# A change to a kernel

A Trainium2 kernel in raw Bass. Each change is traced through the code before it is run; then its result is given, and at the end why.

## The inputs

The reference program's inputs, by name, type and shape:

~~~text
x: float32 [2, 2048, 512]
cond_1024: float32 [2, 512]
itok_BxS_2_50255: int32 [2, 2048]
L0_cond_W: float32 [512, 1024]
L0_cond_b: float32 [512]
L0_cond_alpha: float32 [512]
L1_cond_time_maa_k: float32 [512]
L1_cond_time_maa_r: float32 [512]
L1_cond_w_recept: float32 [512, 512]
L1_cond_w_key: float32 [16, 512, 1024]
L1_cond_w_value: float32 [16, 1024, 512]
L2_cond_W_z: float32 [512, 512]
L2_cond_U_z: float32 [512, 512]
L2_cond_C_z: float32 [512, 512]
L2_cond_b_z: float32 [512]
L2_cond_W_r: float32 [512, 512]
L2_cond_U_r: float32 [512, 512]
L2_cond_C_r: float32 [512, 512]
L2_cond_b_r: float32 [512]
L2_cond_W: float32 [512, 512]
L2_cond_U: float32 [512, 512]
L2_cond_C: float32 [512, 512]
L2_cond_b: float32 [512]
L3_cond_base_layer: float32 [512, 512]
L3_cond_w1: float32 [512, 512]
L3_cond_b1: float32 [512]
L3_cond_w2: float32 [512, 8192]
L3_cond_b2: float32 [8192]
L3_cond_ln_g: float32 [512]
L3_cond_ln_b: float32 [512]
~~~

## The kernel

This version passes the check below. Parts that the changes do not touch are left out, as marked.

~~~python
import concourse.bass as bass
from concourse import mybir
from contextlib import ExitStack
F32 = mybir.dt.float32
BF16 = mybir.dt.bfloat16
I32 = mybir.dt.int32
ALU = mybir.AluOpType
ACT = mybir.ActivationFunctionType
AX_X = mybir.AxisListType.X
P = 128
B = 2
T = 2048
D = 512
NG = 4
KC = D // P
S = KC * B
TC = 256
NCH = T // TC
TOKC = TC * B
# ... lines 20 to 34 stand in the diff
LN_EPS = 1e-5
NPIECE = 2 * D * RANK // D
HASH = 5099 % E
def clear_semaphores(nc, sems):
    with nc.Block() as block:
        @block.vector
        def _(dve):
            for sem in sems:
                dve.sem_clear(sem)
def steps8(t, n):
    return t[:, n * S:(n + 1) * S]
def grouped(t):
    return t.rearrange("p (c b) -> p c b", b=B)
def turned(t):
    return t[:, 0:P].rearrange("p (c r) -> p c r", c=KC)[:, :, 0:B]
def wait_alone(k, engine, sem, value):
    engine.wait_ge(sem, value)
    engine.sem_inc(k.passed, 1)
def matvec(pe, bank, w, h):
    for k in range(KC):
        for j in range(NG):
            last = pe.matmul(bank[32 * j:32 * j + B, 0:P], h[:, k, :], w[:, k, j * P:(j + 1) * P],
# ... lines 57 to 64 left out
def conditioning(nc, k, dram):
    with ExitStack() as ctx:
        sb = lambda n, s, d=F32: ctx.enter_context(nc.sbuf_tensor(n, s, d))
        sem = lambda n: ctx.enter_context(nc.semaphore(n))
# ... lines 69 to 76 left out
        ones = sb("ones", [P, P])
        cen = sb("centred", [P, S])
        sq = sb("squares", [P, S])
# ... lines 80 to 82 left out
        hid = sb("hidden", [P, S])
        loads, loads2, low_loaded = sem("c_loads"), sem("c_base"), sem("c_low")
        w2_in = [sem("c_w2_even"), sem("c_w2_odd")]
        xw_ps, xw_ready = sem("c_xw_ps"), sem("c_xw_ready")
        xw_out = [sem("c_xw_out_even"), sem("c_xw_out_odd")]
        v, pes, acts, lowps, lowuse = sem("c_dve"), sem("c_pe"), sem("c_act"), sem("c_lowps"), sem("c_lowuse")
# ... lines 89 to 91 left out
        def _(sp):
# ... lines 93 to 98 left out
            with sp.Fori(0, NPIECE // 2) as i:
                for s in range(2):
                    sp.wait_ge(xw_ready, 2 * i + s + 1)
                    sp.dma_start(w2[:, s], dram["w2"][:, bass.ds(2 * i + s, 1)].rearrange("p o k n -> p (o k) n")).then_inc(w2_in[s], 16)
# ... lines 103 to 113 left out
        def _(dve):
            n = [0]
            def step(ins):
                n[0] += 1
                ins.then_inc(v, 1)
                dve.wait_ge(v, n[0])
# ... lines 120 to 145 left out
            with dve.Fori(0, NPIECE // 2) as i:
                for s in range(2):
                    dve.wait_ge(xw_ps, 2 * i + s + 3)
                    dve.wait_ge(xw_out[s], 16 * i + 16)
                    dve.tensor_tensor(xw[:, s], bank[6 + s][0:B, :], b2[:, s], ALU.add).then_inc(xw_ready, 1)
            dve.wait_ge(loads2, 16)
            for b in range(B):
                for c in range(KC):
                    dve.wait_ge(lowps, b * KC + c + 1)
                    dve.tensor_tensor(k.layer[:, b, c, :], base[:, c, :], bank[(b * KC + c) % 2][:, :], ALU.add).then_inc(lowuse, 1)
            dve.wait_ge(lowuse, B * KC)
        @block.scalar
        def _(act):
# ... lines 159 to 161 left out
            act.activation(hid[:], hp[:], ACT.Gelu).then_inc(acts, 1)
            act.sem_inc(xw_out[0], 16)
            act.sem_inc(xw_out[1], 16)
            with act.Fori(0, NPIECE // 2) as i:
                for s in range(2):
                    act.wait_ge(xw_ready, 2 * i + s + 3)
                    act.dma_start(dram["xw"][:, bass.ds(2 * i + s, 1), :].rearrange("b o n -> b (o n)"), xw[:, s]).then_inc(xw_out[s], 16)
        @block.tensor
        def _(pe):
            def over_features(out, lhs, rhs):
                for c in range(KC):
                    last = pe.matmul(out, lhs(c), rhs(c), start=(c == 0), stop=(c == KC - 1))
                return last
            pe.sem_inc(xw_ps, 2)
# ... lines 176 to 178 left out
            over_features(bank[0][:, 0:2], lambda c: ones[:], lambda c: cond[:, c, :]).then_inc(pes, 1)
            pe.wait_ge(v, 6)
            over_features(bank[1][:, 0:2], lambda c: ones[:], lambda c: grouped(sq[:])[:, c, :]).then_inc(pes, 1)
            for g in range(3):
                for o in range(KC):
                    last = over_features(bank[2 + g][:, o * B:(o + 1) * B], lambda c: cw[:, g, c, o, :], lambda c: cond[:, c, :])
                last.then_inc(pes, 1)
            pe.wait_ge(v, 14)
            for o in range(KC):
                last = over_features(bank[5][:, o * B:(o + 1) * B], lambda c: w1[:, c, o, :], lambda c: grouped(ae[:])[:, c, :])
            last.then_inc(pes, 1)
            pe.wait_ge(acts, 2)
            with pe.Fori(0, NPIECE // 2) as i:
                for s in range(2):
                    pe.wait_ge(w2_in[s], 32 * i + 32)
                    pe.wait_ge(xw_ready, 2 * i + s + 1)
                    over_features(bank[6 + s][0:B, :], lambda c: grouped(hid[:])[:, c, :], lambda c: w2[:, s, c, :]).then_inc(xw_ps, 1)
# ... lines 196 to 202 left out
def routing(nc, k, dram):
    with ExitStack() as ctx:
        sb = lambda n, s, d=F32: ctx.enter_context(nc.sbuf_tensor(n, s, d))
        sem = lambda n: ctx.enter_context(nc.semaphore(n))
        tok = sb("tok", [P, NT], I32)
        ei = sb("expert_i", [P, NT], I32)
        ef = sb("expert", [P, NT])
        iota_e = sb("iota_e", [P, E], I32)
        iota_n = sb("iota_n", [P, NT], I32)
        iota_ef = sb("iota_ef", [P, E])
        trash = sb("trash", [P, NT])
        hot = sb("one_hot", [P, NT, E])
        tot = sb("totals", [P, NT, E])
        run = [sb("run_a", [P, NT, E]), sb("run_b", [P, NT, E])]
        pos = sb("pos", [P, NT])
# ... lines 218 to 236 stand in the diff
            pool.iota(iota_n[:], pattern=[[P, NT]], base=E * CAP, channel_multiplier=1).then_inc(made, 1)
            pool.memset(upto[:], 1.0).then_inc(made, 1)
            pool.memset(k.ident[:], 0.0).then_inc(made, 1)
            pool.memset(ones[:], 1.0).then_inc(made, 1)
            pool.memset(zeros[:], 0.0).then_inc(made, 1)
            pool.wait_ge(made, 6)
            pool.affine_select(out=upto[:], in_=upto[:], pattern=[[1, P]], compare_op=ALU.is_ge, fill=0.0, base=0, channel_multiplier=-1).then_inc(made, 1)
            pool.affine_select(out=k.ident[:], in_=k.ident[:], pattern=[[-1, P]], compare_op=ALU.not_equal, fill=1.0, base=0, channel_multiplier=1).then_inc(made, 1)
        @block.vector
        def _(dve):
            n = [0]
            def step(ins):
                n[0] += 1
                ins.then_inc(v, 1)
                dve.wait_ge(v, n[0])
            dve.wait_ge(tok_in, 16)
            dve.wait_ge(made, 6)
            step(dve.tensor_scalar(ei[:], tok[:], E - 1, None, ALU.bitwise_and))
            step(dve.tensor_scalar(ei[:], ei[:], HASH, None, ALU.mult))
            step(dve.tensor_scalar(ei[:], ei[:], E - 1, None, ALU.bitwise_and))
            step(dve.tensor_copy(ef[:], ei[:]))
            step(dve.tensor_copy(iota_ef[:], iota_e[:]))
            step(dve.tensor_copy(trash[:], iota_n[:]))
            step(dve.tensor_tensor(hot[:], ef[:].unsqueeze(2).to_broadcast([P, NT, E]), iota_ef[:].unsqueeze(1).to_broadcast([P, NT, E]), ALU.is_equal))
            dve.wait_ge(counted, 1)
            step(dve.tensor_copy(tot[:].rearrange("p n e -> p (n e)"), k.banks[1][:, :]))
            step(dve.tensor_copy(run[0][:], tot[:]))
            a = 0
            d = 1
            while d < NT:
                step(dve.tensor_copy(run[1 - a][:, 0:d], run[a][:, 0:d]))
# ... lines 268 to 280 stand in the diff
            step(dve.tensor_copy(k.put[:], dif[:]))
            step(dve.tensor_scalar(slot[:], slot[:], -float(E * CAP), None, ALU.add))
# ... lines 283 to 288 stand in the diff
            pe.wait_ge(v, 7)
# ... lines 290 to 295 stand in the diff
    tag = k.next_run()
    with ExitStack() as ctx:
        sb = lambda n, s, d=F32: ctx.enter_context(nc.sbuf_tensor(n + tag, s, d))
        sems = []
        def sem(n):
            sems.append(ctx.enter_context(nc.semaphore(n + tag)))
            return sems[-1]
        loads, ready = sem("s_loads"), sem("s_ready")
        if with_l:
            wh = sb("l_wh", [P, KC, D])
            wz = sb("l_wz", [P, KC, KC, P])
            vecs = sb("l_b_alpha", [P, 2, KC])
            leak = sb("leak", [P, S])
# ... lines 309 to 311 left out
            warm = sb("warm", [P, D], BF16)
            tl = sb("l_t", [P, P])
            pl, gl, gx, hl, up = (sb(n, [P, S]) for n in ("l_pre", "l_gate", "l_gate_x", "l_h_leak", "l_update"))
            l_proj, l_projected, l_staged, l_ps, l_pre, l_gate, l_chain, l_h, l_added = (sem("l_" + n) for n in (
                "proj", "projected", "staged", "ps", "pre", "gate", "chain", "h", "added"))
            bl = k.banks[7]
        if with_g:
# ... lines 319 to 323 left out
            pz, pr, ph, gz, gr, gh, rh, zh, keep = (sb(n, [P, S]) for n in (
                "pre_z", "pre_r", "pre_h", "gate_z", "gate_r", "cand", "rh", "z_cand", "keep_h"))
            g_proj, g_projected, g_staged, g_added = (sem("g_" + n) for n in ("proj", "projected", "staged", "added"))
            r_ps, z_ps, h_ps, pre_r, pre_z, pre_h, r_gate, z_gate, cand, rh_ready, g_chain, g_h = (sem("g_" + n) for n in (
# ... lines 328 to 342 left out
        def _(pe):
            pe.wait_ge(loads, n_loads)
            pe.wait_ge(ready, 1)
            with pe.Fori(0, CM) as c:
                if with_l:
                    for o in range(KC):
                        if with_g:
                            pe.wait_ge(g_projected, c * (3 * KC) + KC)
                        for q in range(KC):
                            last = pe.matmul(k.banks[o][:, :], wz[:, q, o, :], chunk_steps(k.A, leaky * CM + c)[:, :, q, :],
                                             start=(q == 0), stop=(q == KC - 1))
                        last.then_inc(l_proj, 1)
                if with_g:
                    for g in range(3):
                        for o in range(KC):
# ... lines 358 to 360 left out
                            for q in range(KC):
                                last = pe.matmul(k.banks[o][:, :], wg[:, g, q, o, :], chunk_steps(k.A, gru * CM + c)[:, :, q, :],
# ... lines 363 to 381 left out
        def _(act):
# ... lines 383 to 386 left out
            with act.Fori(0, CM) as c:
# ... lines 388 to 394 left out
                if with_g:
                    act.wait_ge(g_added, c * (2 * NBLK) + 2)
                    for g in range(3):
                        for o in range(KC):
                            act.wait_ge(g_proj, c * (3 * KC) + g * KC + o + 1)
                            for b in range(B):
                                last = act.activation(xg[:, g].rearrange("p (t c b) -> p t c b", c=KC, b=B)[:, :, o, b],
# ... lines 402 to 424 left out
        def _(pool):
# ... lines 426 to 443 left out
            with pool.Fori(0, CM) as c:
# ... lines 445 to 454 left out
                with pool.Fori(0, NBLK - 1) as i:
                    for half, a, b in halves():
# ... lines 457 to 461 left out
                        if with_g:
                            pool.tensor_copy(g_ring[:, :, a:b], xg[:, :, bass.ds(ahead, HB * S)]).then_inc(g_staged, 1)
# ... lines 464 to 466 left out
        def _(dve):
            if with_l:
# ... lines 469 to 473 left out
                dve.sem_inc(l_h, 1)
            if with_g:
                for t in (bz, br, bh):
                    dve.memset(t[:, 0:P], 0.0)
                dve.sem_inc(g_h, 1)
# ... lines 479 to 485 left out
            def pre_activation(bank, t, x, out, ps, st, chain, links, done):
# ... lines 487 to 489 left out
                dve.tensor_tensor(grouped(out[:]), turned(t), grouped(x), ALU.add).then_inc(done, 1)
            with dve.Fori(0, CM) as c:
                with dve.Fori(0, NBLK) as i:
                    for u in range(U):
                        st = c * TC + i * U + u
                        if with_l:
# ... lines 496 to 498 left out
                            dve.tensor_tensor(hl[:], steps8(k.h_leaky, (u - 1) % U), leak[:], ALU.mult).then_inc(l_chain, 1)
# ... lines 500 to 505 left out
                        if with_l:
                            dve.wait_ge(l_gate, st + 1)
                            dve.tensor_tensor(gx[:], gl[:], steps8(x_ring, u), ALU.mult).then_inc(l_chain, 1)
                            dve.wait_ge(l_chain, 4 * st + 3)
                            dve.tensor_tensor(up[:], gx[:], hl[:], ALU.add).then_inc(l_chain, 1)
                        if with_g:
                            dve.wait_ge(r_gate, st + 1)
                            dve.tensor_tensor(rh[:], gr[:], h, ALU.mult).then_inc(rh_ready, 1)
                            pre_activation(bz, tz, steps8(g_ring[:, Z], u), pz, z_ps, st, g_chain, 5 * st + 2, pre_z)
                            dve.wait_ge(z_gate, st + 1)
                            dve.scalar_tensor_tensor(keep[:], gz[:], -1.0, h, ALU.add, ALU.mult).then_inc(g_chain, 1)
                            pre_activation(bh, th, steps8(g_ring[:, H], u), ph, h_ps, st, g_chain, 5 * st + 4, pre_h)
                            dve.wait_ge(cand, st + 1)
                            dve.tensor_tensor(zh[:], gz[:], gh[:], ALU.mult).then_inc(g_chain, 1)
                            dve.wait_ge(g_chain, 5 * st + 5)
                            if u % HB == 0:
                                dve.wait_ge(g_added, (c * NBLK + i) * 2 + u // HB + 1)
                            dve.tensor_tensor(steps8(k.h_gru, u), zh[:], keep[:], ALU.subtract).then_inc(g_h, 1)
    clear_semaphores(nc, sems)
def experts(nc, k, dram, m):
    tag = k.next_run()
    with ExitStack() as ctx:
        sb = lambda n, s, d=F32: ctx.enter_context(nc.sbuf_tensor(n + tag, s, d))
        sems = []
        def sem(n):
# ... lines 531 to 537 stand in the diff
            "maa_in", "shifted", "mixed", "rows_t", "rows_ready", "idx_ready", "scattered", "rows_free"))
        with ExitStack() as c1:
            dx = c1.enter_context(nc.sbuf_tensor("dx" + tag, [P, TC, KC, B], F32))
            xk = c1.enter_context(nc.sbuf_tensor("xk" + tag, [P, KC, B, TC], F32))
            rows = c1.enter_context(nc.sbuf_tensor("rows" + tag, [P, TPC, D], F32))
            put = [c1.enter_context(nc.sbuf_tensor(f"put{n}" + tag, [P, 1], I32)) for n in range(TPC)]
            block = c1.enter_context(nc.Block())
            @block.sync
            def _(sp):
                sp.dma_start(maa[:], dram["maa"]).then_inc(maa_in, 16)
                for s in range(2):
                    sp.dma_start(key[s][:], dram["w_key"][s]).then_inc(w_in[s], 16)
                    sp.dma_start(val[s][:], dram["w_value"][s]).then_inc(w_in[s], 16)
            @block.vector
            def _(dve):
                dve.wait_ge(maa_in, 16)
                dve.sem_inc(mixed, 1)
                with dve.Fori(0, CM) as c:
                    now = chunk_steps(k.A, m * CM + c)
                    dve.tensor_copy(k.before[:, bass.ds((m * CM + c + 1) * S, S)], k.A[:, bass.ds((m * CM + c + 1) * (TC * S), S)]).then_inc(shifted, 1)
                    minus_previous(dve, dx, k, now, m * CM + c).then_inc(shifted, 1)
                    dve.wait_ge(shifted, 2 * c + 2)
                    dve.wait_ge(rows_t, c * TPC + TPC)
                    for o in range(KC):
                        last = dve.scalar_tensor_tensor(xk[:, o].rearrange("p b t -> p t b"), dx[:, :, o, :], maa[:, 0, o:o + 1],
                                                 now[:, :, o, :], ALU.mult, ALU.add)
                    last.then_inc(mixed, 1)
                    dve.wait_ge(mixed, c + 2)
                    wait_alone(k, dve, rows_free, c + 1)
                    for n in range(TPC):
                        last = dve.tensor_copy(put[n][:], k.put[:, bass.ds((m * CM + c) * TH + (n // TH) * (NT // B) + n % TH, 1)])
                    last.then_inc(idx_ready, 1)
            @block.tensor
            def _(pe):
                pe.sem_inc(rows_t, TPC)
                with pe.Fori(0, CM) as c:
                    pe.wait_ge(mixed, c + 2)
                    for n in range(TPC):
                        pe.wait_ge(rows_ready, c * TPC + n + 1)
                        for o in range(KC):
                            last = pe.transpose(k.banks[n][:, o * P:(o + 1) * P], xk[:, o, n // TH, (n % TH) * P:(n % TH + 1) * P], k.ident[:])
                        last.then_inc(rows_t, 1)
            @block.scalar
            def _(act):
                act.sem_inc(rows_ready, TPC)
                with act.Fori(0, CM) as c:
                    act.wait_ge(rows_free, c + 1)
                    for n in range(TPC):
                        act.wait_ge(rows_t, c * TPC + n + 1 + TPC)
                        act.activation(rows[:, n, :], k.banks[n][:, :], ACT.Copy).then_inc(rows_ready, 1)
            @block.gpsimd
            def _(pool):
                pool.sem_inc(rows_free, 1)
                with pool.Fori(0, CM) as c:
                    pool.wait_ge(idx_ready, c + 1)
                    for n in range(TPC):
                        wait_alone(k, pool, rows_ready, c * TPC + n + 1 + TPC)
                        pool.indirect_dma_start(out=dram["expert_in"][:, :], out_offset=bass.IndirectOffsetOnAxis(ap=put[n][:, 0:1], axis=0),
                                                in_=rows[:, n, :], in_offset=None).then_inc(scattered, 16)
# ... lines 597 to 679 stand in the diff
    with ExitStack() as ctx:
        sb = lambda n, s, d=F32: ctx.enter_context(nc.sbuf_tensor(n + tag, s, d))
        sems = []
        def sem(n):
            sems.append(ctx.enter_context(nc.semaphore(n + tag)))
            return sems[-1]
        maa = sb("maa_again", [P, 2, KC])
        wr = sb("w_recept", [P, KC, KC, P])
        dx = sb("dxr", [P, TC, KC, B])
        xr = sb("xr", [P, KC, TOKC])
        r = sb("recept", [P, KC, TC, B])
        get = [sb(f"get{n}", [P, 1], I32) for n in range(TPC)]
        y = sb("y_rows", [P, TPC, D])
        ry = sb("r_times_y", [P, TPC, KC, P])
        loads, shifted, mixed, r_ps, r_ready, idx_ready, yt_ps, mulled, added = (sem("g_" + n) for n in (
            "loads", "shifted", "mixed", "r_ps", "r_ready", "idx_ready", "yt_ps", "mulled", "added"))
        gathered = [sem(f"g_gathered{n}") for n in range(TPC)]
        block = ctx.enter_context(nc.Block())
        @block.sync
        def _(sp):
            sp.dma_start(maa[:], dram["maa"]).then_inc(loads, 16)
            sp.dma_start(wr[:], dram["w_recept"]).then_inc(loads, 16)
        @block.vector
        def _(dve):
            dve.wait_ge(loads, 32)
            dve.sem_inc(mulled, TPC)
            with dve.Fori(0, CM) as i:
                now = chunk_steps(k.A, m * CM + i)
                wait_alone(k, dve, yt_ps, i * TPC + TPC)
                for n in range(TPC):
                    last = dve.tensor_copy(get[n][:], k.get[:, bass.ds((m * CM + i) * TH + (n // TH) * (NT // B) + n % TH, 1)])
                last.then_inc(idx_ready, 1)
                minus_previous(dve, dx, k, now, m * CM + i).then_inc(shifted, 1)
                dve.wait_ge(shifted, i + 1)
                dve.wait_ge(r_ps, i * KC + KC)
                for o in range(KC):
                    last = dve.scalar_tensor_tensor(xr[:, o].rearrange("p (t b) -> p t b", b=B), dx[:, :, o, :], maa[:, 1, o:o + 1],
                                                    now[:, :, o, :], ALU.mult, ALU.add)
                last.then_inc(mixed, 1)
                dve.wait_ge(r_ready, i * KC + 2 * KC)
                for n in range(TPC):
                    b, h = n // TH, n % TH
                    dve.wait_ge(yt_ps, i * TPC + n + 1 + TPC)
                    dve.tensor_tensor(ry[:, n], r[:, :, h * P:(h + 1) * P, b], k.banks[4 + n][:, :].rearrange("p (c t) -> p c t", c=KC), ALU.mult).then_inc(mulled, 1)
                    dve.wait_ge(mulled, i * TPC + n + 1 + TPC)
                    here = k.A[:, bass.ds(S + (m * CM + i) * (TC * S) + h * (P * S), P * S)].rearrange("p (t c b) -> p c t b", c=KC, b=B)[:, :, :, b]
                    dve.tensor_tensor(here, here, ry[:, n], ALU.add).then_inc(added, 1)
                dve.wait_ge(added, (i + 1) * TPC)
        @block.tensor
        def _(pe):
            pe.wait_ge(loads, 32)
            pe.sem_inc(yt_ps, TPC)
            pe.sem_inc(r_ps, KC)
            with pe.Fori(0, CM) as i:
                pe.wait_ge(mixed, i + 1)
                pe.wait_ge(r_ready, i * KC + KC)
                for o in range(KC):
                    for q in range(KC):
                        last = pe.matmul(k.banks[o][:, :], wr[:, q, o, :], xr[:, q, :], start=(q == 0), stop=(q == KC - 1))
                    last.then_inc(r_ps, 1)
                for n in range(TPC):
                    pe.wait_ge(gathered[n], 16 * i + 16)
                    pe.wait_ge(mulled, i * TPC + n + 1)
                    for o in range(KC):
                        last = pe.transpose(k.banks[4 + n][:, o * P:(o + 1) * P], y[:, n, o * P:(o + 1) * P], k.ident[:])
                    last.then_inc(yt_ps, 1)
        @block.scalar
        def _(act):
            act.sem_inc(r_ready, KC)
            with act.Fori(0, CM) as i:
                act.wait_ge(mulled, i * TPC + TPC)
                for o in range(KC):
                    act.wait_ge(r_ps, i * KC + o + 1 + KC)
                    act.activation(r[:, o].rearrange("p t b -> p (t b)"), k.banks[o][:, :], ACT.Sigmoid).then_inc(r_ready, 1)
        @block.gpsimd
        def _(pool):
            with pool.Fori(0, CM) as i:
                pool.wait_ge(idx_ready, i + 1)
                wait_alone(k, pool, yt_ps, i * TPC + TPC)
                for n in range(TPC):
                    pool.indirect_dma_start(out=y[:, n, :], out_offset=None, in_=dram["expert_out"][:, :],
                                            in_offset=bass.IndirectOffsetOnAxis(ap=get[n][:, 0:1], axis=0)).then_inc(gathered[n], 16)
    clear_semaphores(nc, sems)
def adapted_output(nc, k, dram, out):
    with ExitStack() as ctx:
        sem = lambda n: ctx.enter_context(nc.semaphore(n))
        o_sb = [ctx.enter_context(nc.sbuf_tensor(f"out_sb{s}", [P, TC * S], F32)) for s in range(2)]
        out_ps, out_ready = sem("o_ps"), sem("o_ready")
        stored = [sem("o_stored0"), sem("o_stored1")]
        block = ctx.enter_context(nc.Block())
        @block.tensor
        def _(pe):
            with pe.Fori(0, NCH) as c:
                for o in range(KC):
                    pe.wait_ge(out_ready, c * KC + o + 1)
                    for b in range(B):
                        for q in range(KC):
                            last = pe.matmul(k.banks[o][:, b * TC:(b + 1) * TC], k.layer[:, b, q, o * P:(o + 1) * P],
                                             chunk_steps(k.A, c)[:, :, q, b], start=(q == 0 and b == 0), stop=(q == KC - 1),
                                             skip_group_check=True)
                    last.then_inc(out_ps, 1)
        @block.vector
        def _(dve):
            dve.sem_inc(out_ready, KC)
            dve.sem_inc(stored[0], 16)
            dve.sem_inc(stored[1], 16)
            with dve.Fori(0, NCH // 2) as i:
                for s in range(2):
                    c = 2 * i + s
                    dve.wait_ge(stored[s], 16 * i + 16)
                    for o in range(KC):
                        dve.wait_ge(out_ps, c * KC + o + 1)
                        dve.scalar_tensor_tensor(o_sb[s][:].rearrange("p (t c b) -> p b t c", c=KC, b=B)[:, :, :, o],
                                                 chunk_steps(k.A, c)[:, :, o, :].rearrange("p t b -> p b t"), 2.0,
                                                 k.banks[o][:, :].rearrange("p (b t) -> p b t", b=B), ALU.mult, ALU.add).then_inc(out_ready, 1)
        @block.sync
        def _(sp):
            with sp.Fori(0, NCH // 2) as i:
                for s in range(2):
                    c = 2 * i + s
                    sp.wait_ge(out_ready, c * KC + 2 * KC)
                    sp.dma_start(out[:, bass.ds(c * (TC * S), TC * S)], o_sb[s][:]).then_inc(stored[s], 16)
# ... lines 802 to 808 left out
def cond_resid_program(nc, dram, out):
    dram["xw"] = nc.dram_tensor("adapter_rows", (B, NPIECE, D), F32, kind="Internal").ap()
    dram["expert_in"] = nc.dram_tensor("expert_in", (E * CAP + NTOK, D), F32, kind="Internal").ap()
    dram["expert_out"] = nc.dram_tensor("expert_out", (E * CAP + 1, D), F32, kind="Internal").ap()
    with ExitStack() as ctx:
        k = Kept()
        keep = lambda n, s, d=F32: ctx.enter_context(nc.sbuf_tensor(n, s, d))
        k.A = keep("acts", [P, (T + 1) * S])
        k.layer = keep("layer", [P, B, KC, D])
        k.vg = keep("gru_const", [P, 3, S])
        k.bgru = keep("gru_bias", [P, 3, KC])
        k.ident = keep("ident", [P, P])
        k.h_leaky = keep("h_leaky", [P, U * S])
        k.h_gru = keep("h_gru", [P, U * S])
# ... lines 823 to 828 stand in the diff
        conditioning(nc, k, dram)
        routing(nc, k, dram)
# ... lines 831 to 845 stand in the diff
    import numpy as np
    import concourse.bacc as bacc
    from concourse.bass_utils import run_bass_kernel_spmd
    def features_first(a, *axes):
        a = np.ascontiguousarray(a)
        for ax in sorted((x % a.ndim for x in axes), reverse=True):
            s = a.shape
            a = a.reshape(s[:ax] + (4, 4, 32) + s[ax + 1:])
            a = np.moveaxis(a, ax + 1, ax)
            a = a.reshape(s[:ax] + (4, 128) + s[ax + 1:])
        return a
    def moving(w):
        return np.ascontiguousarray(features_first(w, 0).transpose(1, 0, 2))
    def stationary(w):
        return np.ascontiguousarray(features_first(w, 0, 1).transpose(1, 0, 2, 3))
    def vector(v):
        return features_first(v, 0).T
# ... lines 863 to 869 stand in the diff
    b2 = a["L3_cond_b2"].reshape(2, 4, 4, 32, RANK).transpose(0, 4, 2, 1, 3).reshape(1, NPIECE * D)
    arrays = {
        "x": x.reshape(P, T * S),
        "cond": features_first(a["cond_1024"], 1).transpose(2, 1, 0).reshape(P, S),
        "tok": a["itok_BxS_2_50255"].reshape(NT, P).T,
        "wh": moving(w0[:, :D].T),
        "wz": stationary(w0[:, D:].T),
        "l0v": np.stack([vector(a["L0_cond_b"]), vector(a["L0_cond_alpha"])], 1),
        "maa": np.stack([vector(a["L1_cond_time_maa_k"]), vector(a["L1_cond_time_maa_r"])], 1),
        "w_recept": stationary(a["L1_cond_w_recept"].T),
        "w_key": wk,
        "w_value": wv,
        "ug": np.stack([moving(a["L2_cond_" + n]) for n in ("U_z", "U_r", "U")]),
# ... lines 883 to 885 left out
        "base": stationary(a["L3_cond_base_layer"]).reshape(P, KC, D),
        "w1": stationary(a["L3_cond_w1"]),
        "w2": w2,
        "b2": np.broadcast_to(b2, (B, NPIECE * D)),
# ... lines 890 to 893 left out
    dram = {n[3:]: nc.dram_tensor(n, v.shape, mybir.dt.from_np(v.dtype), kind="ExternalInput").ap() for n, v in arrays.items()}
# ... lines 895 to 898 left out
~~~

## The check

Each version is built for the chip and then run in the instruction-level simulator with its race detector on. The run must end, and the outputs must be finite and agree with the reference within bounds. A version can fail by a data race, a semaphore race, a deadlock, NaN or inf, wrong values, a read of memory that it has not written, or a refusal by the build. The simulator fills memory that was never written with NaN and refuses most reads of bytes that still belong to an earlier tile.

## Change 1, to the kernel above

~~~diff
--- before.py
+++ after.py
@@ -20,15 +20,17 @@
 U = 32
 HB = U // 2
 NBLK = TC // U
-NM = 2
+NM = 4
 CM = NCH // NM
 E = 16
 F = 1024
 FC = F // P
 CAP = B * T // E
-SC = CAP // P
+PASSES = CAP // P
+FH = F // 512
 NTOK = B * T
 NT = NTOK // P
+Q = NT // B // NM
 TPC = TOKC // P
 TH = TC // P
 RANK = 8
@@ -218,19 +220,24 @@
         keep = sb("keep", [P, NT])
         slot = sb("slot", [P, NT])
         dif = sb("dif", [P, NT])
+        rank = sb("rank", [P, NT])
+        late = sb("late", [P, NT])
+        pairs = sb("pairs_f", [1, 2 * NM])
         upto = sb("upto", [P, P])
         ones = sb("r_ones", [P, P])
         zeros = sb("r_zeros", [P, D])
-        tok_in, made, v, counted, zero_out = sem("r_tok"), sem("r_made"), sem("r_dve"), sem("r_counted"), sem("r_zero_out")
+        tok_in, made, v, counted, late_made, late_counted, zero_out = (sem("r_" + n) for n in (
+            "tok", "made", "dve", "counted", "late_made", "late_counted", "zero_out"))
         block = ctx.enter_context(nc.Block())
         @block.sync
         def _(sp):
             sp.dma_start(tok[:], dram["tok"]).then_inc(tok_in, 16)
             sp.wait_ge(made, 6)
-            for n in range(E * SC):
+            for n in range(E * PASSES):
                 sp.dma_start(dram["expert_in"][n * P:(n + 1) * P, :], zeros[:]).then_inc(zero_out, 16)
+                sp.dma_start(dram["expert_out"][n * P:(n + 1) * P, :], zeros[:]).then_inc(zero_out, 16)
             sp.dma_start(dram["expert_out"][E * CAP:E * CAP + 1, :], zeros[0:1, :]).then_inc(zero_out, 16)
-            sp.wait_ge(zero_out, 16 * (E * SC + 1))
+            sp.wait_ge(zero_out, 16 * (2 * E * PASSES + 1))
         @block.gpsimd
         def _(pool):
             pool.iota(iota_e[:], pattern=[[1, E]], base=0, channel_multiplier=0).then_inc(made, 1)
@@ -268,13 +275,35 @@
                 step(dve.tensor_tensor(run[1 - a][:, d:NT], run[a][:, d:NT], run[a][:, 0:NT - d], ALU.add))
                 a = 1 - a
                 d *= 2
-            step(dve.tensor_tensor(tot[:], run[a][:], tot[:], ALU.subtract))
-            step(dve.tensor_tensor(tot[:], tot[:], k.banks[0][:, :].rearrange("p (n e) -> p n e", e=E), ALU.add))
-            step(dve.tensor_tensor(tot[:], tot[:], hot[:], ALU.mult))
-            step(dve.tensor_reduce(pos[:], tot[:], AX_X, ALU.add))
+            within = k.banks[0][:, :].rearrange("p (n e) -> p n e", e=E)
+            def place(out, before):
+                step(dve.tensor_tensor(before[:], before[:], within, ALU.add))
+                step(dve.tensor_tensor(before[:], before[:], hot[:], ALU.mult))
+                step(dve.tensor_reduce(out[:], before[:], AX_X, ALU.add))
+            step(dve.tensor_tensor(run[a][:], run[a][:], tot[:], ALU.subtract))
+            place(pos, run[a])
             step(dve.tensor_scalar(keep[:], pos[:], float(CAP), None, ALU.is_le))
-            step(dve.tensor_scalar(slot[:], ef[:], float(CAP), -1.0, ALU.mult, ALU.add))
-            step(dve.tensor_tensor(slot[:], slot[:], pos[:], ALU.add))
+            tiles = lambda t: t[:].rearrange("p (g q) e -> p g q e", q=Q)
+            a = 0
+            d = 1
+            step(dve.tensor_copy(run[0][:], tot[:]))
+            while d < Q:
+                step(dve.tensor_copy(tiles(run[1 - a])[:, :, 0:d], tiles(run[a])[:, :, 0:d]))
+                step(dve.tensor_tensor(tiles(run[1 - a])[:, :, d:Q], tiles(run[a])[:, :, d:Q], tiles(run[a])[:, :, 0:Q - d], ALU.add))
+                a = 1 - a
+                d *= 2
+            for q in range(Q):
+                step(dve.tensor_tensor(tiles(run[1 - a])[:, NM:2 * NM, q], tiles(run[a])[:, NM:2 * NM, q], tiles(run[a])[:, 0:NM, Q - 1], ALU.add))
+            step(dve.tensor_copy(run[1 - a][:, 0:NT // B], run[a][:, 0:NT // B]))
+            a = 1 - a
+            step(dve.tensor_tensor(run[a][:], run[a][:], tot[:], ALU.subtract))
+            place(rank, run[a])
+            step(dve.tensor_scalar(late[:], rank[:], float(P), None, ALU.is_gt))
+            step(dve.tensor_scalar(slot[:], ef[:], float(P), -1.0, ALU.mult, ALU.add))
+            step(dve.tensor_tensor(slot[:], slot[:], rank[:], ALU.add))
+            step(dve.tensor_scalar(dif[:], late[:], float((E - 1) * P), None, ALU.mult))
+            step(dve.tensor_tensor(slot[:], slot[:], dif[:], ALU.add))
+            dve.tensor_tensor(late[:], late[:], keep[:], ALU.mult).then_inc(late_made, 1)
             step(dve.tensor_tensor(dif[:], slot[:], trash[:], ALU.subtract))
             step(dve.tensor_tensor(dif[:], dif[:], keep[:], ALU.mult))
             step(dve.tensor_tensor(dif[:], dif[:], trash[:], ALU.add))
@@ -283,6 +312,13 @@
             step(dve.tensor_tensor(slot[:], slot[:], keep[:], ALU.mult))
             step(dve.tensor_scalar(slot[:], slot[:], float(E * CAP), None, ALU.add))
             step(dve.tensor_copy(k.get[:], slot[:]))
+            dve.wait_ge(late_counted, 1)
+            step(dve.tensor_reduce(pairs[:].rearrange("p (b m) -> p b m", b=B),
+                                   k.banks[2][0:1, 0:NT].rearrange("p (b m q) -> p b m q", b=B, m=NM), AX_X, ALU.add))
+            step(dve.tensor_tensor(pairs[:, 0:NM], pairs[:, 0:NM], pairs[:, NM:2 * NM], ALU.add))
+            step(dve.tensor_scalar(pairs[:, 0:NM], pairs[:, 0:NM], 1.0, None, ALU.min))
+            step(dve.tensor_scalar(pairs[:, 0:NM], pairs[:, 0:NM], float(E // 2), float(E // 2), ALU.mult, ALU.add))
+            step(dve.tensor_copy(k.pairs[:], pairs[:, 0:NM]))
         @block.tensor
         def _(pe):
             pe.wait_ge(made, 8)
@@ -290,6 +326,8 @@
             flat = hot[:].rearrange("p n e -> p (n e)")
             pe.matmul(k.banks[0][:, :], upto[:], flat, start=True, stop=True)
             pe.matmul(k.banks[1][:, :], ones[:], flat, start=True, stop=True).then_inc(counted, 1)
+            pe.wait_ge(late_made, 1)
+            pe.matmul(k.banks[2][:, 0:NT], ones[:], late[:], start=True, stop=True).then_inc(late_counted, 1)
 def recurrences(nc, k, dram, leaky, gru):
     Z, R, H = range(3)
     with_l, with_g = leaky is not None, gru is not None
@@ -531,7 +569,7 @@
             sems.append(ctx.enter_context(nc.semaphore(n + tag)))
             return sems[-1]
         maa = sb("maa", [P, 2, KC])
-        key = [sb(f"w_key{s}", [P, KC, FC, P]) for s in range(2)]
+        key = [sb(f"w_key{s}", [P, KC, F]) for s in range(2)]
         val = [sb(f"w_value{s}", [P, FC, D]) for s in range(2)]
         w_in = [sem(f"m_w_in{s}") for s in range(2)]
         maa_in, shifted, mixed, rows_t, rows_ready, idx_ready, scattered, rows_free = (sem("m_" + n) for n in (
@@ -597,83 +635,99 @@
                     pool.wait_ge(scattered, 16 * TPC * (c + 1))
                     pool.sem_inc(rows_free, 1)
         with ExitStack() as c2:
-            xin = [c2.enter_context(nc.sbuf_tensor(f"xin{s}" + tag, [P, SC, D], F32)) for s in range(2)]
-            xt = c2.enter_context(nc.sbuf_tensor("xt" + tag, [P, KC, CAP], F32))
-            rel = [c2.enter_context(nc.sbuf_tensor(f"relu{s}" + tag, [P, CAP], F32)) for s in range(2)]
-            hid = c2.enter_context(nc.sbuf_tensor("hid" + tag, [P, FC, CAP], F32))
-            yo = c2.enter_context(nc.sbuf_tensor("yo" + tag, [P, SC, D], F32))
+            sb2 = lambda n, s: c2.enter_context(nc.sbuf_tensor(n + tag, s, F32))
+            xin = [sb2(f"xin{s}", [P, D]) for s in range(2)]
+            xt = sb2("xt", [P, KC, P])
+            rel = [sb2(f"relu{h}", [P, 512]) for h in range(FH)]
+            sq = [sb2(f"hidden_rows{h}", [P, 512]) for h in range(FH)]
+            hid = sb2("hidden", [P, FC, P])
+            yo = [sb2(f"yo{s}", [P, D]) for s in range(2)]
             x_in = [sem(f"m_x_in{s}") for s in range(2)]
-            turned_ps, xt_ready, key_ps, rel_ready, hid_ready, val_ps, yo_ready, y_out = (
+            y_out = [sem(f"m_y_out{s}") for s in range(2)]
+            x_ps, xt_ready, key_ps, rel_ready, sq_ready, hid_ps, hid_ready, val_ps, yo_ready = (
                 sem("m_" + n) for n in (
-                    "turned_ps", "xt_ready", "key_ps", "rel_ready", "hid_ready", "val_ps", "yo_ready", "y_out"))
+                    "x_ps", "xt_ready", "key_ps", "rel_ready", "sq_ready", "hid_ps", "hid_ready", "val_ps", "yo_ready"))
             block = c2.enter_context(nc.Block())
+            def pairs_of(engine):
+                return engine.value_load(k.pairs[0:1, bass.ds(m, 1)], min_val=E // 2, max_val=PASSES * E // 2)
+            def slots(name, item):
+                return dram[name][bass.ds(item * P, P), :]
             @block.sync
             def _(sp):
+                pairs = pairs_of(sp)
                 for s in range(2):
-                    sp.dma_start(xin[s][:], dram["expert_in"][s * CAP:(s + 1) * CAP, :].rearrange("(s p) d -> p s d", p=P)).then_inc(x_in[s], 16)
-                with sp.Fori(0, E // 2 - 1) as i:
+                    sp.dma_start(xin[s][:], slots("expert_in", s)).then_inc(x_in[s], 16)
+                with sp.Fori(0, pairs - 1) as i:
                     for s in range(2):
-                        sp.wait_ge(val_ps, (2 * i + s + 2) * SC)
-                        nxt = 2 * i + s + 2
-                        sp.dma_start(key[s][:], dram["w_key"][bass.ds(nxt, 1)].rearrange("e p a b c -> (e p) a b c")).then_inc(w_in[s], 16)
-                        sp.dma_start(val[s][:], dram["w_value"][bass.ds(nxt, 1)].rearrange("e p a b -> (e p) a b")).then_inc(w_in[s], 16)
-                        sp.dma_start(xin[s][:], dram["expert_in"][bass.ds(nxt * CAP, CAP), :].rearrange("(s p) d -> p s d", p=P)).then_inc(x_in[s], 16)
+                        item = 2 * i + s + 2
+                        sp.wait_ge(val_ps, 2 * i + s + 1)
+                        sp.dma_start(key[s][:], dram["w_key"][bass.ds(item % E, 1)].rearrange("e p a b -> (e p) a b")).then_inc(w_in[s], 16)
+                        sp.dma_start(val[s][:], dram["w_value"][bass.ds(item % E, 1)].rearrange("e p a b -> (e p) a b")).then_inc(w_in[s], 16)
+                        sp.dma_start(xin[s][:], slots("expert_in", item)).then_inc(x_in[s], 16)
             @block.tensor
             def _(pe):
-                pe.sem_inc(key_ps, FC)
-                pe.sem_inc(val_ps, SC)
-                with pe.Fori(0, E // 2) as i:
+                pairs = pairs_of(pe)
+                with pe.Fori(0, pairs) as i:
                     for s in range(2):
-                        e = 2 * i + s
+                        item = 2 * i + s
                         pe.wait_ge(x_in[s], 16 * i + 16)
-                        pe.wait_ge(xt_ready, e * SC + SC)
-                        for h in range(SC):
+                        for o in range(KC):
+                            last = pe.transpose(k.banks[0][:, o * P:(o + 1) * P], xin[s][:, o * P:(o + 1) * P], k.ident[:])
+                        last.then_inc(x_ps, 1)
+                        pe.wait_ge(w_in[s], 32 * i + 32)
+                        pe.wait_ge(xt_ready, item + 1)
+                        for h in range(FH):
+                            pe.wait_ge(rel_ready, item * FH + h + 1)
                             for o in range(KC):
-                                last = pe.transpose(k.banks[h][:, o * P:(o + 1) * P], xin[s][:, h, o * P:(o + 1) * P], k.ident[:])
-                            last.then_inc(turned_ps, 1)
-                        pe.wait_ge(w_in[s], 32 * i + 32)
-                        pe.wait_ge(xt_ready, e * SC + 2 * SC)
+                                last = pe.matmul(k.banks[1 + h][:, :], xt[:, o, :], key[s][:, o, h * 512:(h + 1) * 512], start=(o == 0), stop=(o == KC - 1))
+                            last.then_inc(key_ps, 1)
+                        for h in range(FH):
+                            pe.wait_ge(sq_ready, item * FH + h + 1)
+                            pe.wait_ge(hid_ready, item * FH + h + 1)
+                            for f in range(KC):
+                                last = pe.transpose(k.banks[3 + h][:, f * P:(f + 1) * P], sq[h][:, f * P:(f + 1) * P], k.ident[:])
+                            last.then_inc(hid_ps, 1)
+                        pe.wait_ge(yo_ready, item + 1)
                         for f in range(FC):
-                            pe.wait_ge(rel_ready, e * FC + f + 1)
-                            for o in range(KC):
-                                last = pe.matmul(k.banks[2 + f % 2][:, 0:CAP], key[s][:, o, f, :], xt[:, o, :], start=(o == 0), stop=(o == KC - 1))
-                            last.then_inc(key_ps, 1)
-                        pe.wait_ge(hid_ready, e * FC + FC + 2)
-                        pe.wait_ge(yo_ready, e * SC + SC)
-                        for h in range(SC):
-                            for f in range(FC):
-                                last = pe.matmul(k.banks[4 + h][:, :], hid[:, f, h * P:(h + 1) * P], val[s][:, f, :], start=(f == 0), stop=(f == FC - 1))
-                            last.then_inc(val_ps, 1)
+                            if f % KC == 0:
+                                pe.wait_ge(hid_ready, item * FH + f // KC + 1 + FH)
+                            last = pe.matmul(k.banks[5][:, :], hid[:, f, :], val[s][:, f, :], start=(f == 0), stop=(f == FC - 1))
+                        last.then_inc(val_ps, 1)
             @block.scalar
             def _(act):
-                act.sem_inc(rel_ready, 2)
-                with act.Fori(0, E) as e:
-                    for f in range(FC):
-                        act.wait_ge(key_ps, e * FC + f + 1 + FC)
-                        act.wait_ge(hid_ready, e * FC + f + 1)
-                        act.activation(rel[f % 2][:], k.banks[2 + f % 2][:, 0:CAP], ACT.Relu).then_inc(rel_ready, 1)
-                    act.wait_ge(yo_ready, e * SC + 2 * SC)
-                    act.dma_start(dram["expert_out"][bass.ds(e * CAP, CAP), :].rearrange("(s p) d -> p s d", p=P), yo[:]).then_inc(y_out, 16)
-                act.wait_ge(y_out, 16 * (E + 1))
+                pairs = pairs_of(act)
+                act.sem_inc(rel_ready, FH)
+                with act.Fori(0, pairs) as i:
+                    for s in range(2):
+                        item = 2 * i + s
+                        for h in range(FH):
+                            act.wait_ge(key_ps, item * FH + h + 1)
+                            act.activation(rel[h][:], k.banks[1 + h][:, :], ACT.Relu).then_inc(rel_ready, 1)
+                        act.wait_ge(yo_ready, item + 2)
+                        act.dma_start(slots("expert_out", item), yo[s][:]).then_inc(y_out[s], 16)
+                for s in range(2):
+                    wait_alone(k, act, y_out[s], pairs * 16 + 16)
             @block.vector
             def _(dve):
-                dve.sem_inc(xt_ready, SC)
-                dve.sem_inc(hid_ready, 2)
-                dve.sem_inc(yo_ready, SC)
-                dve.sem_inc(y_out, 16)
-                with dve.Fori(0, E) as e:
-                    dve.wait_ge(key_ps, e * FC + FC)
-                    for h in range(SC):
-                        dve.wait_ge(turned_ps, e * SC + h + 1)
-                        dve.tensor_copy(xt[:, :, h * P:(h + 1) * P], k.banks[h][:, :].rearrange("p (c t) -> p c t", c=KC)).then_inc(xt_ready, 1)
-                    dve.wait_ge(val_ps, e * SC + SC)
-                    for f in range(FC):
-                        dve.wait_ge(rel_ready, e * FC + f + 1 + 2)
-                        dve.tensor_tensor(hid[:, f, :], rel[f % 2][:], rel[f % 2][:], ALU.mult).then_inc(hid_ready, 1)
-                    dve.wait_ge(y_out, 16 * e + 16)
-                    for h in range(SC):
-                        dve.wait_ge(val_ps, e * SC + h + 1 + SC)
-                        dve.tensor_copy(yo[:, h, :], k.banks[4 + h][:, :]).then_inc(yo_ready, 1)
+                pairs = pairs_of(dve)
+                dve.sem_inc(hid_ready, FH)
+                dve.sem_inc(yo_ready, 1)
+                for s in range(2):
+                    dve.sem_inc(y_out[s], 16)
+                with dve.Fori(0, pairs) as i:
+                    for s in range(2):
+                        item = 2 * i + s
+                        dve.wait_ge(x_ps, item + 1)
+                        dve.tensor_copy(xt[:].rearrange("p c t -> p (c t)"), k.banks[0][:, :]).then_inc(xt_ready, 1)
+                        for h in range(FH):
+                            dve.wait_ge(rel_ready, item * FH + h + 1 + FH)
+                            dve.tensor_tensor(sq[h][:], rel[h][:], rel[h][:], ALU.mult).then_inc(sq_ready, 1)
+                        for h in range(FH):
+                            dve.wait_ge(hid_ps, item * FH + h + 1)
+                            dve.tensor_copy(hid[:, h * KC:(h + 1) * KC].rearrange("p f t -> p (f t)"), k.banks[3 + h][:, :]).then_inc(hid_ready, 1)
+                        dve.wait_ge(y_out[s], 16 * i + 16)
+                        dve.wait_ge(val_ps, item + 1)
+                        dve.tensor_copy(yo[s][:], k.banks[5][:, :]).then_inc(yo_ready, 1)
     clear_semaphores(nc, sems)
 def combine(nc, k, dram, m):
     tag = k.next_run()
@@ -823,6 +877,7 @@
         k.before = keep("before", [P, (NCH + 1) * S])
         k.put = keep("put", [P, NT], I32)
         k.get = keep("get", [P, NT], I32)
+        k.pairs = keep("pairs", [1, NM], I32)
         k.banks = [ctx.enter_context(nc.psum_tensor(f"bank{n}", [P, 512], F32)) for n in range(8)]
         k.passed = ctx.enter_context(nc.semaphore("passed"))
         k.x_loaded = ctx.enter_context(nc.semaphore("x_loaded"))
@@ -831,15 +886,10 @@
         recurrences(nc, k, dram, 0, None)
         experts(nc, k, dram, 0)
         combine(nc, k, dram, 0)
-        if NM == 2:
-            recurrences(nc, k, dram, 1, 0)
-            experts(nc, k, dram, 1)
-            combine(nc, k, dram, 1)
-        else:
-            with nc.Fori(1, NM) as m:
-                recurrences(nc, k, dram, m, m - 1)
-                experts(nc, k, dram, m)
-                combine(nc, k, dram, m)
+        with nc.Fori(1, NM) as m:
+            recurrences(nc, k, dram, m, m - 1)
+            experts(nc, k, dram, m)
+            combine(nc, k, dram, m)
         recurrences(nc, k, dram, None, NM - 1)
         adapted_output(nc, k, dram, out)
 def kernel(**inputs):
@@ -863,7 +913,7 @@
     a = {n: np.asarray(v) for n, v in inputs.items()}
     w0 = a["L0_cond_W"]
     x = features_first(a["x"], 2).transpose(3, 1, 2, 0)
-    wk = features_first(a["L1_cond_w_key"], 1).reshape(E, KC, P, FC, P).transpose(0, 2, 1, 3, 4)
+    wk = features_first(a["L1_cond_w_key"], 1).transpose(0, 2, 1, 3)
     wv = features_first(a["L1_cond_w_value"], 2).reshape(E, FC, P, KC * P).transpose(0, 2, 1, 3)
     w2 = features_first(a["L3_cond_w2"], 0).reshape(KC, P, 2, KC, KC, 32, RANK)
     w2 = w2.transpose(1, 2, 6, 0, 4, 3, 5).reshape(P, NPIECE, KC, D)
~~~

### Trace

1. The diff in order.
- Constants: `NM` 2→4, so `CM` = 2. New `PASSES` = 2, `FH` = 2, `Q` = 32/2/4 = 4.
- Routing declarations: `rank`, `late`, `pairs`, and semaphores `late_made`, `late_counted`. The sync queue also zeroes `expert_out`.
- Routing DVE: `place`, a second scan giving `rank`, a new slot formula, `late`, `k.pairs` from bank 2.
- Routing PE: a third matmul into bank 2.
- Experts, allocation: `key` becomes [P, KC, F]. Second block: one 128-row item at a time, banks 0 to 5, new semaphores, trip count from `k.pairs`.
- Program: `k.pairs` kept, `nc.Fori(1, NM)` unconditional. Host: `wk` transposed without splitting F.

2. Zeroing. The loop issues 2·16·2 = 64 DMAs plus one, and the wait is `16 * (2 * E * PASSES + 1)` = 1040 = 65·16. Their source follows `made` ≥ 6, the sixth being the `zeros` memset. Rows end at 4096 = `E * CAP`, and the last row of `expert_out` is separate. Counts agree.

3. First scan. After d = 1, 2, 4, 8, 16, `a` is 1. `run[1]` minus `tot` is exclusive, plus `within` (inclusive, bank 0) gives the 1-based position. `tot` now survives for the second scan. Each operation passes through `step`, which waits on its own increment. `within` is the only PSUM input beside an SBUF one.

4. Second scan. 32 tiles view as 8 groups of 4: groups 0..3 are batch 0, 4..7 batch 1. d = 1 writes `run[1]`, d = 2 writes `run[0]`, so a = 0. The four `q` steps write groups 4..7 of `run[1]` by adding the batch 0 total at index Q-1 = 3 of the same macro. The copy fills tiles 0..15 of `run[1]`. All 32 are written before the subtraction. Macro m in experts takes columns `(m * CM + c) * TH + ...`, four per batch from 4m: the same grouping. The 4-D slices have three free dimensions, with q and e contiguous, so nothing exceeds three free dimensions.

5. Can two kept tokens of a macro share a row, or a row pass the end? Rank r ≤ 128 gives e·128 + r − 1; r > 128 adds 15·128, giving (16 + e)·128 + r − 129. Kept tokens have pos ≤ 256, and rank ≤ pos because a macro's predecessors are a subset in the same order. Rows are unique and stay at or below 4095. Dropped tokens go to their own trash row for put and 4096 for get. All values are exact in fp32.

6. `late` handoff. `dve.tensor_tensor(late[:], late[:], keep[:], ALU.mult).then_inc(late_made, 1)` has no DVE wait, but the following DVE operations use `dif`, `slot`, `trash` and `keep`, never `late`. The earlier reader of `late` was stepped. PE waits `late_made` ≥ 1, writes bank 2, and increments `late_counted`; DVE waits on that before reading. DVE reads bank 0 only during earlier work, and PE touches bank 2: different banks, no collision. `pairs` becomes min(count, 1)·8 + 8, that is 8 or 16. `k.pairs` is written in a stepped copy in routing's block, before any experts block.

7. Input side of an item. SP prefetches items 0 and 1; then for i up to pairs−2 it loads item 2i+s+2 after `val_ps` ≥ 2i+s+1. For item 2 that means item 0's value matmuls are done, so `xin[0]`, `key[0]` and `val[0]` are free. Last item: 15 or 31, rows ending at 2048 or 4096. `item % E` maps 16..31 back to 0..15. `w_in[s]` gets 32 per item, with the first 32 from the earlier block, and PE waits 32i+32. `x_in[s]` waits 16i+16. Later increments are issued only after those waits passed, so no foreign increment can fill them.

8. Bank 0 and `xt`. PE transposes item 1 into bank 0 after having waited `xt_ready` ≥ 1 in item 0, so the copy out is complete. DVE rewrites `xt` after `x_ps` ≥ 2, raised by a PE instruction behind item 0's key matmuls; the Trainium skill's tensor engine page says matmuls complete in program order. It had also waited `val_ps` ≥ 1.

9. Key side. `rel_ready` starts at 2. Item 0 needs 1 and 2; item 1 needs 3 and 4, ACT's reads of banks 1 and 2; item 15 needs 31 and 32. Could ACT overwrite `rel[h]` while DVE squares the previous one? ACT needs `key_ps` for the next item, and PE raises that only after its waits `sq_ready` ≥ item·2+h+1, for both halves of the previous item. This chain orders it. DVE waits 3 and 4 for item 0, matching the activations themselves.

10. Transposed hidden rows. PE waits `sq_ready` 1, 2 and `hid_ready` 1, 2 (preset 2) in item 0; item 1 needs `hid_ready` 3, 4, the copies out of banks 3 and 4. DVE rewrites `sq[h]` only after waiting `hid_ps` of the previous item. `hid` is rewritten after `val_ps` of the previous item. The value matmuls wait 3 at f = 0 and 4 at f = 4 in item 0, the two copies. Column h·512 + f·128 + p of `key` matches row order (FC, P) of `val`. Each output is 512 fp32, one bank.

11. Output. PE needs `yo_ready` ≥ item+1 (preset 1), so bank 5 has been copied out. DVE waits `y_out[s]` ≥ 16i+16: preset for i = 0, then the earlier store. ACT waits item+2. The final waits are 16·pairs + 16 for each s: 144 for 8 pairs, preset plus eight stores. No circular wait appears: key, relu, square, transpose, copy, value, copy, store run in a line.

12. Memory and the loop. In c2 the buffers shrink; `key` keeps 16384 bytes. c1's scatters are waited, so reuse is ordered. `expert_in` rows left from an earlier macro are finite and no get index names their outputs. A skipped second pass occurs only with no kept late token. Each phase in the loop ends in `clear_semaphores`, with every DMA semaphore waited before. The unprinted lines of `recurrences` cannot be checked for `m` held in a register; the printed ones index with `leaky * CM + c` only.

13. Builder side. `value_load` with bounds 8 and 16 bounds item at 31. A register-valued trip count and `item % E` are forms no printed passing line uses; the Trainium skill does not say how the builder handles them, and no printed line contradicts them.

14. Weighing. No fault is found. The riskiest new access is ACT's rewrite of `rel[h]`, closed by `pe.wait_ge(sq_ready, item * FH + h + 1)` ahead of the next key matmuls. The remaining doubt is the dynamic loop forms. The expected result is a pass.

Verdict before the run: it passes the check (chance of passing: 79 in 100).

### Result

The version failed with a semaphore race.

~~~text
SemaphoreRace: Pool (I-8698) drains, which waits for semaphore $205 m_scattered_run5 to reach 256, the software DGE's count for the DMAs it queued on it, but the semaphore is at 128 after being decremented or cleared without a dma_reset: on hardware Pool is still waiting (dma_reset the semaphore before clearing it).
~~~

## Trying a fix

Pool drains and expects `m_scattered_run5` at 256, its software DGE count, but finds 128. One `experts` call queues `CM` * `TPC` = 2 * 4 scatters of 16, or 128. `nc.Fori(1, NM)` runs that body again on the same semaphore. `clear_semaphores` set it to zero in between, while the DGE count ran on: 256 against 128 in the second trip. The unconditional loop set this off; with `NM` = 2 each call was written out once. `gathered` in `combine` is cleared in the same way. A repair must keep count and semaphore level. A `dma_reset` would do, but no printed line shows its form, so these five semaphores are kept for the whole program, never cleared, and waited on at counts that include `m * CM`.

~~~diff
--- before.py
+++ after.py
@@ -573,6 +573,7 @@
         val = [sb(f"w_value{s}", [P, FC, D]) for s in range(2)]
         w_in = [sem(f"m_w_in{s}") for s in range(2)]
-        maa_in, shifted, mixed, rows_t, rows_ready, idx_ready, scattered, rows_free = (sem("m_" + n) for n in (
-            "maa_in", "shifted", "mixed", "rows_t", "rows_ready", "idx_ready", "scattered", "rows_free"))
+        maa_in, shifted, mixed, rows_t, rows_ready, idx_ready, rows_free = (sem("m_" + n) for n in (
+            "maa_in", "shifted", "mixed", "rows_t", "rows_ready", "idx_ready", "rows_free"))
+        scattered = k.scattered
         with ExitStack() as c1:
             dx = c1.enter_context(nc.sbuf_tensor("dx" + tag, [P, TC, KC, B], F32))
@@ -633,5 +634,5 @@
                         pool.indirect_dma_start(out=dram["expert_in"][:, :], out_offset=bass.IndirectOffsetOnAxis(ap=put[n][:, 0:1], axis=0),
                                                 in_=rows[:, n, :], in_offset=None).then_inc(scattered, 16)
-                    pool.wait_ge(scattered, 16 * TPC * (c + 1))
+                    pool.wait_ge(scattered, 16 * TPC * (m * CM + c + 1))
                     pool.sem_inc(rows_free, 1)
         with ExitStack() as c2:
@@ -748,5 +749,5 @@
         loads, shifted, mixed, r_ps, r_ready, idx_ready, yt_ps, mulled, added = (sem("g_" + n) for n in (
             "loads", "shifted", "mixed", "r_ps", "r_ready", "idx_ready", "yt_ps", "mulled", "added"))
-        gathered = [sem(f"g_gathered{n}") for n in range(TPC)]
+        gathered = k.gathered
         block = ctx.enter_context(nc.Block())
         @block.sync
@@ -793,5 +794,5 @@
                     last.then_inc(r_ps, 1)
                 for n in range(TPC):
-                    pe.wait_ge(gathered[n], 16 * i + 16)
+                    pe.wait_ge(gathered[n], 16 * (m * CM + i) + 16)
                     pe.wait_ge(mulled, i * TPC + n + 1)
                     for o in range(KC):
@@ -881,4 +882,6 @@
         k.banks = [ctx.enter_context(nc.psum_tensor(f"bank{n}", [P, 512], F32)) for n in range(8)]
         k.passed = ctx.enter_context(nc.semaphore("passed"))
+        k.scattered = ctx.enter_context(nc.semaphore("scattered"))
+        k.gathered = [ctx.enter_context(nc.semaphore(f"gathered{n}")) for n in range(TPC)]
         k.x_loaded = ctx.enter_context(nc.semaphore("x_loaded"))
         conditioning(nc, k, dram)
~~~

The scatter semaphore now climbs by 128 per macro to 512, and each `gathered[n]` by 32 to 128, as the DGE counts do. Each wait asks for exactly what earlier macros and the current macro's chunks up to the current one supply, and the next increments are issued after it. The risks are the loop register `m` inside a wait on Pool or PE, five semaphores held throughout, and a second fault in the loop's later trips or in left-out lines. A pass is likelier than not. Chance of passing: 77 in 100.

The patched version passed the check.

The run confirms that five uncleared semaphores with waits counted on by `m * CM` end the mismatch; the patched version was not run on a chip. It cures the fault and keeps the loop and the macros, at the price of five semaphores held throughout. "The unconditional loop set this off" is false: the old `else` already looped for any `NM` but 2, so `NM = 4` did. The `gathered` hunks were not tested alone.

## Why change 1 failed

The rule comes from the message: a semaphore raised by software-DGE DMAs must not be cleared without a `dma_reset` if such DMAs are queued on it again and Pool drains afterwards. Before the change each `experts` call was emitted and run once under its own tag, so no scatter instruction ran again after its semaphore had been cleared. The message says that Pool would still be waiting on hardware; no chip was run.

The trace in hindsight. Step 12 went wrong: "Each phase in the loop ends in `clear_semaphores`, with every DMA semaphore waited before." It took a completed wait as enough to make a clear harmless, and never asked whether the software DGE keeps a count of its own that the clear leaves behind. Its remark that the printed lines of `recurrences` index with `leaky * CM + c` only is false, since one indexes with `gru * CM + c`, but it had no part in the failure.

The printed code had the parts: the tag is taken from `next_run()` when the code is emitted, so all three trips of `nc.Fori(1, NM)` share one set of semaphores, and `clear_semaphores` is a plain `sem_clear`.

Step 1 recorded the loop becoming unconditional, yet no step ran its second trip by semaphore values. Step 13 placed the remaining doubt on the register trip count and `item % E`; the patched version leaves both as they were and passes, so they were not the obstacle.

To carry over. When a change turns unrolled phases into a runtime loop, list each semaphore raised by Pool-issued DMAs and see whether a plain clear falls between two trips. Compare the total queued over all trips with the value the semaphore holds, besides checking the kernel's own waits.
